# A change to a kernel

A Trainium2 kernel in raw Bass. Each change is traced through the code before it is run; then its result is given, and at the end why.

## The inputs

From the reference program:

~~~python
kernel_name = 'mk_xattn_ffn_d1_seqx_r8_439aa6'
~~~

The reference program's inputs, by name, type and shape:

~~~text
x: float32 [8, 256, 128]
ctx_1024: float32 [8, 512, 128]
L0_xattn_Wq: float32 [128, 128]
L0_xattn_Wk: float32 [128, 128]
L0_xattn_Wv: float32 [128, 128]
L0_xattn_Wo: float32 [128, 128]
L0_ffn_Wg: float32 [8, 128]
L0_ffn_ln_scale: float32 [8, 128]
L0_ffn_ln_bias: float32 [8, 128]
L0_ffn_W1: float32 [8, 128, 32]
L0_ffn_b1: float32 [8, 32]
L0_ffn_W2: float32 [8, 32, 128]
L0_ffn_b2: float32 [8, 128]
~~~

## The kernel

This version passes the check below. Parts that the changes do not touch are left out, as marked.

~~~python
import concourse.bass as bass
from concourse import mybir
from contextlib import ExitStack
F32 = mybir.dt.float32
BF16 = mybir.dt.bfloat16
ALU = mybir.AluOpType
ACT = mybir.ActivationFunctionType
AX = mybir.AxisListType
P = 128
HEADS = 16
LN_EPS = 1e-5
PARTS = 3
GH = 4
DVE_BANKS = 4
def cross_attention_moe(nc, x, ctx, Wq, Wk, Wv, Wo, Wg, ln_scale, ln_bias, W1, b1, W2, b2, out):
    B, N, D = x.shape
    L = ctx.shape[1]
    C = D // HEADS
    NB, LB = N // P, L // P
    GROUPS = HEADS // GH
    BANKS = GH * LB // 2
    KROWS = PARTS * PARTS * C
    TERM = PARTS * C
    E, H = b1.shape
    EH = E * H
    HB = EH // P
    T = B * NB
    SCALE = float(D) ** -0.5
    RING = DVE_BANKS
    LASTG = B * GROUPS
# ... lines 31 to 34 left out
    with ExitStack() as stack:
        def sb(name, shape, dt=F32):
            return stack.enter_context(nc.sbuf_tensor(name, shape, dt))
# ... lines 38 to 41 left out
        ident = sb("ident", [P, P])
        ident_bf = sb("ident_bf", [P, P], BF16)
        w_in = sb("w_in", [P, 4, D])
        w_t = sb("w_t", [P, 4, D])
        x_all = sb("x_all", [P, B, NB, D])
        x2_all = sb("x2_all", [P, B, NB, D])
        ctx_in = sb("ctx_in", [P, LB, D])
        ctx_t = sb("ctx_t", [P, L])
# ... lines 50 to 52 left out
        minus_half = sb("minus_half", [P, T])
        eps = sb("eps", [P, NB])
        zero = sb("zero", [P, 1])
        xn = sb("xn", [P, NB, D])
        xn_t = sb("xn_t", [P, N])
        kf = sb("kf", [P, L])
        qf = sb("qf", [P, N])
        k_rest = sb("k_rest", [P, L])
        q_rest = sb("q_rest", [P, N])
        k_parts = sb("k_parts", [P, PARTS, L], BF16)
        q_parts = sb("q_parts", [P, PARTS, N], BF16)
        k_stack = sb("k_stack", [P, HEADS, L], BF16)
        q_stack = sb("q_stack", [P, HEADS, N], BF16)
        v_ones = sb("v_ones", [P, LB, HEADS, C + 1])
        v_hat = sb("v_hat", [P, GROUPS, GH, LB, 32])
# ... lines 68 to 72 left out
        recip_den = sb("recip_den", [P, NB, GH])
        o_n = sb("o_n", [P, NB, D])
        o_t = sb("o_t", [P, N])
        wg_t = sb("wg_t", [P, E])
        scale_t = sb("scale_t", [P, E])
        bias_t = sb("bias_t", [P, E])
        w1_raw = sb("w1_raw", [P, E, H])
        w1_s = sb("w1_s", [P, E, H])
# ... lines 81 to 94 stand in the diff
        top = sb("top", [P, 4])
# ... lines 96 to 135 stand in the diff
            if not isinstance(value, int) or value > 0:
                eng.wait_ge(semaphore, value)
# ... lines 138 to 157 stand in the diff
            def load_ctx(b):
                sp.dma_start(ctx_in[:, :, :], ctx[b].rearrange("(k p) d -> p k d", p=P)).then_inc(ctx_loaded, 16)
            def heads_of(half):
                return slice(half * HALF, (half + 1) * HALF)
            def load_k(half):
                kd = k_parts_dram.rearrange("b (c h) l -> (b c) h l", h=HEADS)[:, heads_of(half), :]
                for a in range(PARTS):
                    sp.dma_start(k_stack[a * TERM:(a + 1) * TERM, heads_of(half), :], kd).then_inc(half_loaded[half], 16)
            def load_q(half):
                qd = q_parts_dram.rearrange("a b (c h) n -> (a b c) h n", h=HEADS)[:, heads_of(half), :]
                sp.dma_start(q_stack[0:KROWS, heads_of(half), :], qd).then_inc(half_loaded[half], 16)
            def store_k(b):
                sp.wait_ge(k_parts_ready, b + 1)
                sp.dma_start(k_parts_dram.rearrange("b p l -> p b l"), k_parts[:, :, :]).then_inc(k_stored, 16)
                sp.wait_ge(k_stored, (b + 1) * 16)
            def store_q(b):
                sp.wait_ge(q_parts_ready, b + 1)
# ... lines 175 to 182 stand in the diff
                sp.dma_start(x_all[:, b, :, :], x[b].rearrange("(s p) d -> p s d", p=P)).then_inc(x_rest_loaded, 16)
            sp.wait_ge(ctx_transposed, 1)
            load_ctx(1)
            store_k(0)
# ... lines 187 to 191 left out
            with nc.allow_non_contiguous_dma(reason="small weights"):
                sp.dma_start(wg_t[:, :], Wg.rearrange("e d -> d e")).then_inc(small_loaded, 16)
# ... lines 194 to 199 left out
            def batch(b, more):
# ... lines 201 to 203 left out
                sp.wait_ge(half1_loaded, (b + 1) * 16 * LOADS)
                store_k(b + 1)
                sp.wait_ge(scores_ready, (b * GROUPS + 2) * BANKS)
                load_k(0)
                store_q(b + 1)
                load_q(0)
                sp.wait_ge(scores_ready, (b * GROUPS + 4) * BANKS)
                load_k(1)
                load_q(1)
# ... lines 213 to 218 stand in the diff
                             y_sb[:, c % 2, :, :]).then_inc(y_stored[c % 2], 16)
            for stored in y_stored:
                sp.wait_ge(stored, 16 * (T // 8))
# ... lines 222 to 272 stand in the diff
                slot = g
                pool.tensor_tensor(
                    v_hat[:, slot, :, :, 0:C + 1],
                    v_ones[:, :, GH * g:GH * g + GH, :].rearrange("p l h c -> p h l c"),
# ... lines 277 to 328 stand in the diff
                for s in range(NB):
                    dve.bn_aggr(mean_var[:, s, :], stats[:, s, :]).then_inc(moments_ready, 1)
            def x_norm(b):
                dve.wait_ge(moments_ready, 2 * (b + 1))
                dve.wait_ge(rstd_ready, b + 1)
                need(dve, xn_transposed, b)
                for s in range(NB):
                    ins = dve.tensor_scalar(xn[:, s, :], x_all[:, b, s, :], mean_var[:, s, 0:1], rstd[:, s:s + 1],
                                            ALU.subtract, ALU.mult)
                ins.then_inc(xn_ready, 1)
            def copy_ctx_t(b):
                dve.wait_ge(ctx_transposed, b + 1)
                need(dve, v_projected, b)
                dve.tensor_copy(ctx_t[:, :], TB[:, :]).then_inc(ctx_t_ready, 1)
            def copy_k(b):
                dve.wait_ge(k_projected, b + 1)
                need(dve, k_parts_ready, b)
                dve.tensor_copy(kf[:, :], PB[:, :]).then_inc(k_copied, 1)
            def copy_xn_t(b):
                dve.wait_ge(xn_transposed, b + 1)
                need(dve, q_projected, b)
                dve.tensor_copy(xn_t[:, :], TB[:, 0:N]).then_inc(xn_t_ready, 1)
            def copy_q(b):
                dve.wait_ge(q_projected, b + 1)
                need(dve, q_parts_ready, b)
                dve.tensor_scalar(qf[:, :], PB[:, 0:N], SCALE, None, ALU.mult).then_inc(q_copied, 1)
            def copy_v(b):
                dve.wait_ge(v_projected, b + 1)
# ... lines 357 to 375 stand in the diff
                    if k == 3 and live(G - 2):
                        dve.wait_ge(pv_done, G - 1)
                        need(dve, o_transposed, G - 2)
                        dve.tensor_copy(o_sb[:, :], O[:, 0:N]).then_inc(o_copied, 1)
                    if k == 7 and live(G - 2):
                        g2 = (g - 2) % GROUPS
# ... lines 382 to 387 left out
                        dve.tensor_tensor(
                            o_n[:, :, g2 * GH * C:(g2 + 1) * GH * C].rearrange("p s (h c) -> p s h c", h=GH),
                            o_view[:, :, :, 0:C],
                            recip_den[:, :, :].unsqueeze(3).to_broadcast([P, NB, GH, C]),
                            ALU.mult).then_inc(o_normed, 1)
                    if k == 3 and live(G - 1):
                        slot = (g - 1) % GROUPS
# ... lines 395 to 417 stand in the diff
                                dve.wait_ge(o_t_transposed, b)
                                dve.tensor_copy(o_t[:, :], TB[:, 0:N]).then_inc(o_t_copied, 1)
                            if k == 5:
                                dve.wait_ge(wo_projected, b)
# ... lines 422 to 459 stand in the diff
                dve.tensor_tensor(first[:, :, :], logits[:, :, :], top[:, :].unsqueeze(2).to_broadcast([P, 4, E]),
                                  ALU.is_equal).then_inc(first_done, 1)
                dve.wait_ge(first_done, 2 * c + 1)
                dve.tensor_tensor(first[:, :, :], first[:, :, :], order[:, :].unsqueeze(1).to_broadcast([P, 4, E]),
                                  ALU.mult).then_inc(first_done, 1)
# ... lines 465 to 493 stand in the diff
                if not live(G):
                    return
                slot = g
                for k in range(BANKS):
                    act.wait_ge(max_ready, G * BANKS + k + 1)
                    for j in range(2):
                        hq, lb = k // 2, 2 * (k % 2) + j
                        i = hq * LB + lb
                        ins = act.activation(expd[:, slot, hq, lb, :], S[k % RING][:, j * N:(j + 1) * N], ACT.Exp,
                                             bias=neg_max[:, k, j:j + 1], scale=1.0,
# ... lines 504 to 538 stand in the diff
                for s in range(NB):
                    ins = transpose(TB[:, s * P:(s + 1) * P], xn[:, s, :])
                ins.then_inc(xn_transposed, 1)
            def project_q(b):
# ... lines 543 to 557 stand in the diff
                for k in range(BANKS):
                    if live(G):
                        if k == 0 and g == 0:
                            pe.wait_ge(half0_loaded, (b + 1) * 16 * LOADS)
                        if k == 0 and g == GROUPS // 2:
                            pe.wait_ge(half1_loaded, (b + 1) * 16 * LOADS)
                        need(pe, exps_done, G * BANKS + k + 1 - RING)
                        h = GH * g + k // 2
                        for j in range(2):
                            lb = 2 * (k % 2) + j
                            ins = pe.matmul(S[k % RING][:, j * N:(j + 1) * N],
                                            k_stack[0:KROWS, h, lb * P:(lb + 1) * P],
                                            q_stack[0:KROWS, h, :], start=True, stop=True)
                        ins.then_inc(scores_ready, 1)
                    if k == 5 and live(G - 2):
                        pe.wait_ge(o_copied, G - 1)
                        need(pe, o_normed, G - 2)
                        for s in range(NB):
# ... lines 576 to 592 stand in the diff
                            pe.wait_ge(o_normed, G - 2)
                            for s in range(NB):
                                ins = transpose(TB[:, s * P:(s + 1) * P], o_n[:, s, :])
                            ins.then_inc(o_t_transposed, 1)
                        if k == 4:
                            pe.wait_ge(o_t_copied, b)
                            for s in range(NB):
                                ins = pe.matmul(TB[:, s * P:(s + 1) * P], o_t[:, s * P:(s + 1) * P], w_t[:, 3, :],
                                                start=True, stop=True)
                            ins.then_inc(wo_projected, 1)
                    lag = 1 if k >= PV_FROM else 2
                    lb = k - PV_FROM + (lag - 1) * BANKS
                    if lb < LB and live(G - lag):
                        slot = (g - lag) % GROUPS
                        if lb == 0:
                            pe.wait_ge(v_hat_ready, G)
                            need(pe, o_copied, G - 1)
                        for hq in range(GH):
                            ins = pe.matmul(O[32 * hq:32 * hq + 32, 0:N], v_hat[:, slot, hq, lb, :],
                                            expd[:, slot, hq, lb, :], start=(lb == 0), stop=(lb == LB - 1),
# ... lines 613 to 673 stand in the diff
    import numpy as _np
    import concourse.bacc as _bacc
    from concourse import mybir as _mybir
# ... lines 677 to 688 left out
~~~

## The check

Each version is built for the chip and then run in the instruction-level simulator with its race detector on. The run must end, and the outputs must be finite and agree with the reference within bounds. A version can fail by a data race, a semaphore race, a deadlock, NaN or inf, wrong values, a read of memory that it has not written, or a refusal by the build. The simulator fills memory that was never written with NaN and refuses most reads of bytes that still belong to an earlier tile.

## Change 1, to the kernel above

~~~diff
--- before.py
+++ after.py
@@ -81,14 +81,14 @@
         b1_col = sb("b1_col", [P, HB])
         w2_sb = sb("w2_sb", [P, HB, D])
         b2_sb = sb("b2_sb", [E, D])
+        b2_rest = sb("b2_rest", [E, D])
+        b2_split = sb("b2_split", [E, PARTS, D], BF16)
+        b2_parts = sb("b2_parts", [PARTS * E, D], BF16)
         own = sb("own", [P, HB, E])
         ones_e = sb("ones_e", [P, HB, E])
         own_bias = sb("own_bias", [P, HB, E])
         bias_sum = sb("bias_sum", [P, HB])
         hid_bias = sb("hid_bias", [P, HB])
-        fstats = sb("fstats", [P, T, 6])
-        fmv = sb("fmv", [P, T, 2])
-        frow = sb("frow", [P, 6, T])
         xh = sb("xh", [P, 4, D])
         xh_t = sb("xh_t", [P, 2, 512])
         logits = sb("logits", [P, 4, E])
@@ -96,40 +96,44 @@
         first = sb("first", [P, 4, E])
         ftop = sb("ftop", [P, 4])
         order = sb("order", [P, E])
-        onehot = sb("onehot", [P, 4, E], BF16)
+        onehot = sb("onehot", [P, 2, 4, PARTS, E], BF16)
         hid = sb("hid", [P, 2, HB, 512])
         hid_m = sb("hid_m", [P, 2, HB, 512])
-        mask_t = sb("mask_t", [E, 2, 512])
-        mask_bf = sb("mask_bf", [E, 2, 512], BF16)
+        mask_bf = sb("mask_bf", [PARTS * E, 2, 512], BF16)
         expand = sb("expand", [E, HB, P], BF16)
+        stats2 = sb("stats2", [P, NB, 6])
+        mean_var2 = sb("mean_var2", [P, NB, 2])
+        f_tmp = sb("f_tmp", [P, 6, NB])
+        ffn_scale = sb("ffn_scale", [P, B, NB])
+        ffn_mean = sb("ffn_mean", [P, B, NB])
         y_sb = sb("y_sb", [P, 2, 4, D])
         S = [bank(f"scores{i}") for i in range(RING)]
         O = bank("o_acc")
         TB = bank("transposes")
         PB = bank("projections")
         M = bank("mixed")
-        (consts_ready, ident0, w_loaded, x0_loaded, x_rest_loaded, ctx_loaded, small_loaded, w_transposed,
+        (consts_ready, ident_ready, filled, v_filled, ffn_consts, stats2_done, moments2_ready, w_loaded, x0_loaded, x_rest_loaded, ctx_loaded, small_loaded, w_transposed,
          w_ready, stats_done, moments_ready, eps_added, rstd_ready, xn_ready, xn_transposed, xn_t_ready,
          ctx_transposed, ctx_t_ready, k_projected, k_copied, q_projected, q_copied, v_projected, v_copied,
          k_split, q_split, k_parts_ready, q_parts_ready, k_stored, q_stored, half0_loaded, half1_loaded,
          scores_ready, max_ready, exps_done, recip_ready, v_hat_ready, pv_done, o_copied, o_transposed,
          den_ready, o_normed, o_t_transposed, o_t_copied, wo_projected, x2_ready) = [
             sem(n) for n in (
-                "consts_ready ident0 w_loaded x0_loaded x_rest_loaded ctx_loaded small_loaded w_transposed "
+                "consts_ready ident_ready filled v_filled ffn_consts stats2_done moments2_ready w_loaded x0_loaded x_rest_loaded ctx_loaded small_loaded w_transposed "
                 "w_ready stats_done moments_ready eps_added rstd_ready xn_ready xn_transposed xn_t_ready "
                 "ctx_transposed ctx_t_ready k_projected k_copied q_projected q_copied v_projected v_copied "
                 "k_split q_split k_parts_ready q_parts_ready k_stored q_stored half0_loaded half1_loaded "
                 "scores_ready max_ready exps_done recip_ready v_hat_ready pv_done o_copied o_transposed "
                 "den_ready o_normed o_t_transposed o_t_copied wo_projected x2_ready").split()]
-        (f_stats, f_moments, f_small, xh_ready, xh_transposed, xh_t_ready, hid_projected, gelu_done,
+        (f_small, xh_ready, xh_transposed, xh_t_ready, hid_projected, gelu_done,
          logits_projected, logits_copied, top_done, first_done, ftop_done, onehot_ready, masks_projected, mask_t_ready,
          hid_masked, y_projected, y_ready, y_stored0, y_stored1, w1_scaled, bias_projected, bias_masked, bias_summed,
-         hid_bias_ready) = [
+         hid_bias_ready, b2_stage, b2_split_ready, b2_parts_loaded) = [
             sem(n) for n in (
-                "f_stats f_moments f_small xh_ready xh_transposed xh_t_ready hid_projected gelu_done "
+                "f_small xh_ready xh_transposed xh_t_ready hid_projected gelu_done "
                 "logits_projected logits_copied top_done first_done ftop_done onehot_ready masks_projected mask_t_ready "
                 "hid_masked y_projected y_ready y_stored0 y_stored1 w1_scaled bias_projected bias_masked bias_summed "
-                "hid_bias_ready").split()]
+                "hid_bias_ready b2_stage b2_split_ready b2_parts_loaded").split()]
         half_loaded = (half0_loaded, half1_loaded)
         y_stored = (y_stored0, y_stored1)
         def need(eng, semaphore, value):
@@ -138,20 +142,45 @@
         AHEAD = 3
         PV_FROM = 6
         LOOPS = B - 2
-        def schedule(eng, step):
+        SMALL = 8
+        def schedule(eng, step, before=None):
             for G in range(AHEAD):
+                if G == 2 and before is not None:
+                    before()
                 step(G, 0, G)
             with eng.Fori(0, LOOPS) as r:
                 for i in range(AHEAD, AHEAD + GROUPS):
                     step(r * GROUPS + i, r + i // GROUPS, i % GROUPS)
-            for G in range(LOOPS * GROUPS + AHEAD, LASTG + AHEAD):
+            for G in range(LOOPS * GROUPS + AHEAD, LASTG):
                 step(G, G // GROUPS, G % GROUPS)
+        def finish_with(front, back, eng, step):
+            step(LASTG, B, 0)
+            front(0)
+            step(LASTG + 1, B, 1)
+            front(1)
+            step(LASTG + 2, B, 2)
+            back(0)
+            for c in range(2, T // 4):
+                front(c)
+                back(c - 1)
+            back(T // 4 - 1)
         def stages_next(G):
             return not isinstance(G, int) or G // GROUPS + 1 < B
+        def norms_ahead(G):
+            return not isinstance(G, int) or G // GROUPS + 2 < B
         def finishes(G):
             return not isinstance(G, int) or G >= GROUPS
         def live(G):
             return not isinstance(G, int) or 0 <= G < LASTG
+        def split(eng, full, rest, parts, stage_done, ready, b):
+            zeros = zero[0:full.shape[0], :].to_broadcast([full.shape[0], full.shape[1]])
+            eng.tensor_tensor(parts[:, 0, :], full[:, :], zeros, ALU.add).then_inc(stage_done, 1)
+            eng.wait_ge(stage_done, 3 * b + 1)
+            eng.tensor_tensor(rest[:, :], full[:, :], parts[:, 0, :], ALU.subtract).then_inc(stage_done, 1)
+            eng.wait_ge(stage_done, 3 * b + 2)
+            eng.tensor_tensor(parts[:, 1, :], rest[:, :], zeros, ALU.add).then_inc(stage_done, 1)
+            eng.wait_ge(stage_done, 3 * b + 3)
+            eng.tensor_tensor(parts[:, 2, :], rest[:, :], parts[:, 1, :], ALU.subtract).then_inc(ready, 1)
         block = stack.enter_context(nc.Block())
         @block.sync
         def _(sp):
@@ -175,8 +204,8 @@
                 for t in range(PARTS):
                     sp.dma_start(q_parts_dram[:, t].rearrange("a p n -> p a n"), q_parts[:, :, :]).then_inc(q_stored, 16)
                 sp.wait_ge(q_stored, (b + 1) * 16 * PARTS)
+            load_ctx(0)
             sp.dma_start(x_all[:, 0, :, :], x[0].rearrange("(s p) d -> p s d", p=P)).then_inc(x0_loaded, 16)
-            load_ctx(0)
             for i, w in enumerate((Wq, Wk, Wv, Wo)):
                 sp.dma_start(w_in[:, i, :], w).then_inc(w_loaded, 16)
             for b in range(1, B):
@@ -213,6 +242,9 @@
             with sp.Fori(0, B - 2) as b:
                 batch(b, True)
             batch(B - 2, False)
+            sp.wait_ge(b2_split_ready, 1)
+            for a in range(PARTS):
+                sp.dma_start(b2_parts[a * E:(a + 1) * E, :], b2_split[:, a, :]).then_inc(b2_parts_loaded, 16)
             for c in range(T // 4):
                 sp.wait_ge(y_ready, c + 1)
                 sp.dma_start(out[2 * c:2 * c + 2].rearrange("b (s p) d -> p (b s) d", p=P),
@@ -222,51 +254,29 @@
         @block.gpsimd
         def _(pool):
             for m in (ident, ident_bf):
-                pool.memset(m[:, :], 0.0).then_inc(ident0, 1)
-            pool.memset(own[:, :, :], 1.0).then_inc(ident0, 1)
-            pool.memset(expand[:, :, :], 1.0).then_inc(ident0, 1)
+                pool.memset(m[:, :], 0.0).then_inc(filled, 1)
+            pool.wait_ge(filled, 2)
+            for m in (ident, ident_bf):
+                pool.affine_select(out=m[:, :], in_=m[:, :], compare_op=ALU.not_equal, fill=1.0, base=0,
+                                   pattern=[[-1, P]], channel_multiplier=1).then_inc(ident_ready, 1)
             pool.memset(minus_half[:, :], -0.5).then_inc(consts_ready, 1)
             pool.memset(eps[:, :], LN_EPS).then_inc(consts_ready, 1)
             pool.memset(zero[:, :], 0.0).then_inc(consts_ready, 1)
-            pool.memset(v_hat[:, :, :, :, :], 0.0).then_inc(consts_ready, 1)
-            pool.memset(v_ones[:, :, :, :], 1.0).then_inc(consts_ready, 1)
-            for e in range(E):
-                pool.memset(order[:, e:e + 1], float(E - e)).then_inc(consts_ready, 1)
-            pool.wait_ge(ident0, 4)
-            for m in (ident, ident_bf):
-                pool.affine_select(out=m[:, :], in_=m[:, :], compare_op=ALU.not_equal, fill=1.0, base=0,
-                                   pattern=[[-1, P]], channel_multiplier=1).then_inc(consts_ready, 1)
-            pool.affine_select(out=own[:, :, :], in_=own[:, :, :], compare_op=ALU.is_ge, fill=0.0, base=0,
-                               pattern=[[P, HB], [-H, E]], channel_multiplier=1).then_inc(ident0, 1)
-            pool.affine_select(out=expand[:, :, :], in_=expand[:, :, :], compare_op=ALU.is_ge, fill=0.0, base=0,
-                               pattern=[[P, HB], [1, P]], channel_multiplier=-H).then_inc(ident0, 1)
-            pool.wait_ge(ident0, 6)
-            pool.affine_select(out=expand[:, :, :], in_=expand[:, :, :], compare_op=ALU.is_ge, fill=0.0, base=H - 1,
-                               pattern=[[-P, HB], [-1, P]], channel_multiplier=H).then_inc(consts_ready, 1)
-            pool.affine_select(out=own[:, :, :], in_=own[:, :, :], compare_op=ALU.is_ge, fill=0.0, base=H - 1,
-                               pattern=[[-P, HB], [H, E]], channel_multiplier=-1).then_inc(consts_ready, 1)
+            pool.wait_ge(consts_ready, 3)
             def make_rstd(b):
                 pool.wait_ge(moments_ready, 2 * (b + 1))
                 need(pool, xn_ready, b)
                 pool.tensor_tensor(rstd[:, :], mean_var[:, :, 1], eps[:, :], ALU.add).then_inc(eps_added, 1)
                 pool.wait_ge(eps_added, b + 1)
                 pool.tensor_tensor(rstd[:, :], rstd[:, :], minus_half[:, 0:NB], ALU.pow).then_inc(rstd_ready, 1)
-            def split(full, rest, parts, split_sem, ready, stored, stores, b):
-                need(pool, stored, 16 * stores * b)
-                zeros = zero[:, :].to_broadcast([P, full.shape[1]])
-                pool.tensor_tensor(parts[:, 0, :], full[:, :], zeros, ALU.add).then_inc(split_sem, 1)
-                pool.wait_ge(split_sem, 3 * b + 1)
-                pool.tensor_tensor(rest[:, :], full[:, :], parts[:, 0, :], ALU.subtract).then_inc(split_sem, 1)
-                pool.wait_ge(split_sem, 3 * b + 2)
-                pool.tensor_tensor(parts[:, 1, :], rest[:, :], zeros, ALU.add).then_inc(split_sem, 1)
-                pool.wait_ge(split_sem, 3 * b + 3)
-                pool.tensor_tensor(parts[:, 2, :], rest[:, :], parts[:, 1, :], ALU.subtract).then_inc(ready, 1)
             def split_k(b):
                 pool.wait_ge(k_copied, b + 1)
-                split(kf, k_rest, k_parts, k_split, k_parts_ready, k_stored, 1, b)
+                need(pool, k_stored, 16 * b)
+                split(pool, kf, k_rest, k_parts, k_split, k_parts_ready, b)
             def split_q(b):
                 pool.wait_ge(q_copied, b + 1)
-                split(qf, q_rest, q_parts, q_split, q_parts_ready, q_stored, PARTS, b)
+                need(pool, q_stored, 16 * PARTS * b)
+                split(pool, qf, q_rest, q_parts, q_split, q_parts_ready, b)
             def make_v_hat(G, b, g):
                 pool.wait_ge(recip_ready, G + 1)
                 pool.wait_ge(v_copied, b + 1)
@@ -277,52 +287,71 @@
                     recip_sum[:, slot, :].rearrange("p (h l) -> p h l", h=GH).unsqueeze(3)
                     .to_broadcast([P, GH, LB, C + 1]),
                     ALU.mult).then_inc(v_hat_ready, 1)
-            pool.wait_ge(consts_ready, 9 + E)
             make_rstd(0)
-            split_k(0)
+            pool.memset(v_ones[:, :, :, :], 1.0).then_inc(v_filled, 1)
             split_q(0)
+            make_rstd(1)
+            pool.memset(v_hat[:, :, :, :, :], 0.0).then_inc(v_filled, 1)
+            for e in range(E):
+                pool.memset(order[:, e:e + 1], float(E - e)).then_inc(ffn_consts, 1)
+            pool.memset(own[:, :, :], 1.0).then_inc(filled, 1)
+            pool.memset(expand[:, :, :], 1.0).then_inc(filled, 1)
+            pool.wait_ge(filled, 4)
+            pool.affine_select(out=own[:, :, :], in_=own[:, :, :], compare_op=ALU.is_ge, fill=0.0, base=0,
+                               pattern=[[P, HB], [-H, E]], channel_multiplier=1).then_inc(filled, 1)
+            pool.affine_select(out=expand[:, :, :], in_=expand[:, :, :], compare_op=ALU.is_ge, fill=0.0, base=0,
+                               pattern=[[P, HB], [1, P]], channel_multiplier=-H).then_inc(filled, 1)
+            pool.wait_ge(filled, 6)
+            pool.affine_select(out=own[:, :, :], in_=own[:, :, :], compare_op=ALU.is_ge, fill=0.0, base=H - 1,
+                               pattern=[[-P, HB], [H, E]], channel_multiplier=-1).then_inc(ffn_consts, 1)
+            pool.affine_select(out=expand[:, :, :], in_=expand[:, :, :], compare_op=ALU.is_ge, fill=0.0, base=H - 1,
+                               pattern=[[-P, HB], [-1, P]], channel_multiplier=H).then_inc(ffn_consts, 1)
+            pool.wait_ge(v_filled, 2)
+            def ffn_norm(b):
+                mean, var = mean_var2[:, :, 0], mean_var2[:, :, 1]
+                pool.wait_ge(moments2_ready, 2 * (b + 1))
+                half = minus_half[:, 0:NB]
+                done = b * SMALL
+                def chained(out, in0, in1, op):
+                    nonlocal done
+                    done = done + 1
+                    pool.tensor_tensor(out, in0, in1, op).then_inc(f_small, 1)
+                    pool.wait_ge(f_small, done)
+                zeros = zero[:, :].to_broadcast([P, NB])
+                chained(f_tmp[:, 0, :], var, eps[:, :], ALU.add)
+                chained(f_tmp[:, 1, :], f_tmp[:, 0, :], half, ALU.pow)
+                chained(f_tmp[:, 2, :], f_tmp[:, 1, :], f_tmp[:, 1, :], ALU.mult)
+                chained(f_tmp[:, 3, :], f_tmp[:, 2, :], var, ALU.mult)
+                chained(f_tmp[:, 4, :], f_tmp[:, 3, :], eps[:, :], ALU.add)
+                chained(f_tmp[:, 5, :], f_tmp[:, 4, :], half, ALU.pow)
+                chained(ffn_scale[:, b, :], f_tmp[:, 5, :], f_tmp[:, 1, :], ALU.mult)
+                chained(ffn_mean[:, b, :], mean, zeros, ALU.add)
             def step(G, b, g):
                 if live(G - 1):
                     make_v_hat(G - 1, b - 1 if g == 0 else b, (g - 1) % GROUPS)
-                if stages_next(G):
-                    if g == 0:
-                        make_rstd(b + 1)
-                    if g == 1:
-                        split_k(b + 1)
-                    if g == 2:
+                if g == 1 and stages_next(G):
+                    split_k(b + 1)
+                if g == 2:
+                    if stages_next(G):
                         split_q(b + 1)
-            schedule(pool, step)
-            mean, var = fmv[:, :, 0], fmv[:, :, 1]
-            pool.wait_ge(f_moments, T)
-            done = 0
-            def chained(ins):
-                nonlocal done
-                done += 1
-                ins.then_inc(f_small, 1)
-                pool.wait_ge(f_small, done)
-            chained(pool.tensor_scalar(frow[:, 0, :], var, LN_EPS, None, ALU.add))
-            chained(pool.tensor_tensor(frow[:, 1, :], frow[:, 0, :], minus_half[:, :], ALU.pow))
-            chained(pool.tensor_tensor(frow[:, 2, :], frow[:, 1, :], frow[:, 1, :], ALU.mult))
-            chained(pool.tensor_tensor(frow[:, 3, :], frow[:, 2, :], var, ALU.mult))
-            chained(pool.tensor_scalar(frow[:, 4, :], frow[:, 3, :], LN_EPS, None, ALU.add))
-            chained(pool.tensor_tensor(frow[:, 5, :], frow[:, 4, :], minus_half[:, :], ALU.pow))
-            chained(pool.tensor_tensor(frow[:, 0, :], frow[:, 5, :], frow[:, 1, :], ALU.mult))
+                    if finishes(G):
+                        ffn_norm(b - 1)
+                if g == 3 and norms_ahead(G):
+                    make_rstd(b + 2)
+            def split_b2():
+                pool.wait_ge(small_loaded, 7 * 16)
+                split(pool, b2_sb, b2_rest, b2_split, b2_stage, b2_split_ready, 0)
+            schedule(pool, step, split_b2)
+            for G in range(LASTG, LASTG + AHEAD):
+                step(G, B, G % GROUPS)
         @block.vector
         def _(dve):
-            for i in range(4):
-                dve.wait_ge(w_transposed, 4)
-                src = M[:, i * D:(i + 1) * D]
-                dst = w_t[:, i, :]
-                if i < 2:
-                    src = src.rearrange("p (h c) -> p h c", h=HEADS)
-                    dst = dst.rearrange("p (c h) -> p h c", h=HEADS)
-                dve.tensor_copy(dst, src).then_inc(w_ready, 1)
             def x_stats(b):
                 if isinstance(b, int) and b == 0:
                     dve.wait_ge(x0_loaded, 16)
                 else:
                     dve.wait_ge(x_rest_loaded, 16 * (B - 1))
-                    dve.wait_ge(rstd_ready, b)
+                    dve.wait_ge(xn_ready, b)
                 for s in range(NB):
                     dve.bn_stats(stats[:, s, :], x_all[:, b, s, :]).then_inc(stats_done, 1)
             def x_moments():
@@ -357,19 +386,38 @@
                 need(dve, v_hat_ready, b * GROUPS)
                 dve.tensor_copy(v_ones[:, :, :, 0:C],
                                 PB[:, :].rearrange("p (l h c) -> p l h c", l=LB, h=HEADS)).then_inc(v_copied, 1)
+            copy_ctx_t(0)
+            for i in range(4):
+                dve.wait_ge(w_transposed, 4)
+                src = M[:, i * D:(i + 1) * D]
+                dst = w_t[:, i, :]
+                if i < 2:
+                    src = src.rearrange("p (h c) -> p h c", h=HEADS)
+                    dst = dst.rearrange("p (c h) -> p h c", h=HEADS)
+                dve.tensor_copy(dst, src).then_inc(w_ready, 1)
             x_stats(0)
             dve.wait_ge(stats_done, NB)
             x_moments()
+            copy_k(0)
+            dve.wait_ge(consts_ready, 3)
             x_norm(0)
-            copy_ctx_t(0)
-            copy_k(0)
+            dve.wait_ge(k_copied, 1)
+            split(dve, kf, k_rest, k_parts, k_split, k_parts_ready, 0)
             copy_xn_t(0)
             copy_q(0)
+            x_stats(1)
+            dve.wait_ge(stats_done, 2 * NB)
+            x_moments()
+            x_norm(1)
             def step(G, b, g):
                 for k in range(BANKS):
                     if live(G):
-                        if g == 0 and k == 2 and stages_next(G):
-                            dve.wait_ge(stats_done, (b + 2) * NB)
+                        if g == 3 and k == 3 and norms_ahead(G):
+                            dve.wait_ge(stats_done, (b + 3) * NB)
+                        if g == 2 and k == 6 and finishes(G):
+                            dve.wait_ge(x2_ready, b)
+                        if g == 2 and k == 7 and finishes(G):
+                            dve.wait_ge(stats2_done, b * NB)
                         dve.wait_ge(scores_ready, G * BANKS + k + 1)
                         dve.tensor_reduce(neg_max[:, k, :], S[k % RING][:, :].rearrange("p (j n) -> p j n", j=2),
                                           AX.X, ALU.max, negate=True).then_inc(max_ready, 1)
@@ -395,23 +443,23 @@
                         dve.wait_ge(exps_done, G * BANKS)
                         dve.reciprocal(recip_sum[:, slot, :], row_sum[:, slot, :]).then_inc(recip_ready, 1)
                     if g == 0 and live(G):
-                        if k == 1 and stages_next(G):
-                            x_stats(b + 1)
-                        if k == 2 and stages_next(G):
-                            x_moments()
                         if k == 4:
                             copy_v(b)
-                        if stages_next(G):
-                            if k == 5:
-                                copy_ctx_t(b + 1)
-                            if k == 6:
-                                x_norm(b + 1)
+                        if stages_next(G) and k == 6:
+                            copy_ctx_t(b + 1)
+                    if g == 3 and live(G) and norms_ahead(G):
+                        if k == 1:
+                            x_stats(b + 2)
+                        if k == 4:
+                            x_moments()
+                        if k == 6:
+                            x_norm(b + 2)
                     if g == 1 and stages_next(G):
-                        if k == 0:
+                        if k == 2:
                             copy_k(b + 1)
-                        if k == 2:
+                        if k == 4:
                             copy_xn_t(b + 1)
-                        if k == 6:
+                        if k == 7:
                             copy_q(b + 1)
                     if g == 2 and finishes(G):
                             if k == 2:
@@ -422,38 +470,39 @@
                                 dve.tensor_tensor(x2_all[:, b - 1, :, :], x_all[:, b - 1, :, :],
                                                   TB[:, 0:N].rearrange("p (s d) -> p s d", s=NB),
                                                   ALU.add).then_inc(x2_ready, 1)
-            schedule(dve, step)
-            dve.wait_ge(small_loaded, 7 * 16)
-            dve.tensor_tensor(w1_s[:, :, :], w1_raw[:, :, :], scale_t[:, :].unsqueeze(2).to_broadcast([P, E, H]),
-                              ALU.mult).then_inc(w1_scaled, 1)
-            dve.wait_ge(bias_projected, 1)
-            dve.tensor_tensor(own_bias[:, :, :], own[:, :, :],
-                              PB[:, 0:HB * E].rearrange("p (a e) -> p a e", a=HB), ALU.mult).then_inc(bias_masked, 1)
-            dve.wait_ge(bias_masked, 1)
-            dve.tensor_reduce(bias_sum[:, :], own_bias[:, :, :], AX.X, ALU.add).then_inc(bias_summed, 1)
-            dve.wait_ge(bias_summed, 1)
-            dve.tensor_tensor(hid_bias[:, :], bias_sum[:, :], b1_col[:, :], ALU.add).then_inc(hid_bias_ready, 1)
+                            if k == 6:
+                                if not live(G):
+                                    dve.wait_ge(x2_ready, b)
+                                for s in range(NB):
+                                    dve.bn_stats(stats2[:, s, :], x2_all[:, b - 1, s, :]).then_inc(stats2_done, 1)
+                            if k == 7:
+                                if not live(G):
+                                    dve.wait_ge(stats2_done, b * NB)
+                                for s in range(NB):
+                                    dve.bn_aggr(mean_var2[:, s, :], stats2[:, s, :]).then_inc(moments2_ready, 1)
+            def ffn_weights():
+                dve.wait_ge(small_loaded, 7 * 16)
+                dve.wait_ge(ffn_consts, E + 2)
+                dve.tensor_tensor(w1_s[:, :, :], w1_raw[:, :, :], scale_t[:, :].unsqueeze(2).to_broadcast([P, E, H]),
+                                  ALU.mult).then_inc(w1_scaled, 1)
+                dve.wait_ge(bias_projected, 1)
+                dve.tensor_tensor(own_bias[:, :, :], own[:, :, :],
+                                  M[:, 0:HB * E].rearrange("p (a e) -> p a e", a=HB), ALU.mult).then_inc(bias_masked, 1)
+                dve.wait_ge(bias_masked, 1)
+                dve.tensor_reduce(bias_sum[:, :], own_bias[:, :, :], AX.X, ALU.add).then_inc(bias_summed, 1)
+                dve.wait_ge(bias_summed, 1)
+                dve.tensor_tensor(hid_bias[:, :], bias_sum[:, :], b1_col[:, :], ALU.add).then_inc(hid_bias_ready, 1)
             x2_tiles = x2_all[:, :, :, :].rearrange("p b s d -> p (b s) d")
-            dve.wait_ge(x2_ready, B)
-            for t in range(T):
-                dve.bn_stats(fstats[:, t, :], x2_tiles[:, t, :]).then_inc(f_stats, 1)
-            for t in range(T):
-                dve.wait_ge(f_stats, t + 1)
-                dve.bn_aggr(fmv[:, t, :], fstats[:, t, :]).then_inc(f_moments, 1)
-            dve.wait_ge(f_moments, T)
-            dve.wait_ge(f_small, 7)
-            def norm_tiles(c):
+            def front(c):
+                dve.wait_ge(f_small, SMALL * 2 * (c + 1))
                 need(dve, xh_transposed, c)
                 for s in range(4):
                     t = 4 * c + s
-                    ins = dve.tensor_scalar(xh[:, s, :], x2_tiles[:, t, :], fmv[:, t, 0:1], frow[:, 0, t:t + 1],
-                                            ALU.subtract, ALU.mult)
+                    ins = dve.tensor_scalar(xh[:, s, :], x2_tiles[:, t, :], ffn_mean[:, t // NB, t % NB:t % NB + 1],
+                                            ffn_scale[:, t // NB, t % NB:t % NB + 1], ALU.subtract, ALU.mult)
                 ins.then_inc(xh_ready, 1)
-                dve.wait_ge(xh_transposed, c + 1)
-                dve.tensor_copy(xh_t[:, c % 2, :], TB[:, :]).then_inc(xh_t_ready, 1)
-            def route(c):
                 dve.wait_ge(logits_projected, c + 1)
-                dve.tensor_copy(logits[:, :, :], M[:, 0:4 * E].rearrange("p (s e) -> p s e", s=4)).then_inc(logits_copied, 1)
+                dve.tensor_copy(logits[:, :, :], S[2][:, 0:4 * E].rearrange("p (s e) -> p s e", s=4)).then_inc(logits_copied, 1)
                 dve.wait_ge(logits_copied, c + 1)
                 dve.tensor_reduce(top[:, :], logits[:, :, :], AX.X, ALU.max).then_inc(top_done, 1)
                 dve.wait_ge(top_done, c + 1)
@@ -465,29 +514,23 @@
                 dve.wait_ge(first_done, 2 * c + 2)
                 dve.tensor_reduce(ftop[:, :], first[:, :, :], AX.X, ALU.max).then_inc(ftop_done, 1)
                 dve.wait_ge(ftop_done, c + 1)
-                need(dve, masks_projected, 3 * c - 2)
-                dve.tensor_tensor(onehot[:, :, :], first[:, :, :], ftop[:, :].unsqueeze(2).to_broadcast([P, 4, E]),
+                need(dve, masks_projected, 3 * c - 5)
+                dve.tensor_tensor(onehot[:, c % 2, :, :, :],
+                                  first[:, :, :].unsqueeze(2).to_broadcast([P, 4, PARTS, E]),
+                                  ftop[:, :].unsqueeze(2).unsqueeze(3).to_broadcast([P, 4, PARTS, E]),
                                   ALU.is_equal).then_inc(onehot_ready, 1)
-            def mask_hidden(c):
+            def back(c):
                 for a in range(HB):
                     dve.wait_ge(masks_projected, 3 * c + a + 2)
                     dve.wait_ge(gelu_done, 2 * c + a + 1)
                     dve.tensor_tensor(hid_m[:, c % 2, a, :], hid[:, c % 2, a, :], (S[2], S[3])[a][:, :],
                                       ALU.mult).then_inc(hid_masked, 1)
-            def finish(c):
                 dve.wait_ge(y_projected, c + 1)
                 need(dve, y_stored[c % 2], 16 * (c // 2))
                 dve.tensor_tensor(y_sb[:, c % 2, :, :], x2_tiles[:, 4 * c:4 * c + 4, :],
                                   PB[:, :].rearrange("p (s d) -> p s d", s=4), ALU.add).then_inc(y_ready, 1)
-            norm_tiles(0)
-            route(0)
-            for c in range(T // 4):
-                if c + 1 < T // 4:
-                    norm_tiles(c + 1)
-                mask_hidden(c)
-                if c + 1 < T // 4:
-                    route(c + 1)
-                finish(c)
+            schedule(dve, step, ffn_weights)
+            finish_with(front, back, dve, step)
         @block.scalar
         def _(act):
             def step(G, b, g):
@@ -504,35 +547,42 @@
                                              accum_out=row_sum[:, slot, i:i + 1])
                     ins.then_inc(exps_done, 1)
             schedule(act, step)
-            act.wait_ge(hid_bias_ready, 1)
-            for c in range(T // 4):
-                need(act, hid_masked, 2 * (c - 1))
+            def front(c):
+                act.wait_ge(xh_transposed, c + 1)
+                need(act, hid_projected, 2 * (c - 1))
+                act.activation(xh_t[:, c % 2, :], TB[:, :], ACT.Copy).then_inc(xh_t_ready, 1)
+            def back(c):
                 act.wait_ge(masks_projected, 3 * c + 1)
                 need(act, y_projected, c - 1)
-                act.activation(mask_bf[:, c % 2, :], O[0:E, :], ACT.Copy).then_inc(mask_t_ready, 1)
-                act.activation(mask_t[:, c % 2, :], O[0:E, :], ACT.Copy).then_inc(mask_t_ready, 1)
+                act.activation(mask_bf[:, c % 2, :], S[3][0:PARTS * E, :], ACT.Copy).then_inc(mask_t_ready, 1)
+                need(act, hid_masked, 2 * (c - 1))
+                act.wait_ge(hid_bias_ready, 1)
                 for a in range(HB):
                     act.wait_ge(hid_projected, 2 * c + a + 1)
                     act.activation(hid[:, c % 2, a, :], S[a][:, :], ACT.Gelu, bias=hid_bias[:, a:a + 1],
                                    scale=1.0).then_inc(gelu_done, 1)
+            finish_with(front, back, act, step)
         @block.tensor
         def _(pe):
             def transpose(o, i):
                 return pe.transpose(o, i, ident[:, :])
-            pe.wait_ge(consts_ready, 9 + E)
-            for i in range(4):
+            def transpose_weights():
                 pe.wait_ge(w_loaded, 16 * 4)
-                transpose(M[:, i * D:(i + 1) * D], w_in[:, i, :]).then_inc(w_transposed, 1)
+                for i in range(4):
+                    transpose(M[:, i * D:(i + 1) * D], w_in[:, i, :]).then_inc(w_transposed, 1)
             def transpose_ctx(b):
                 pe.wait_ge(ctx_loaded, 16 * (b + 1))
                 need(pe, xn_t_ready, b)
                 for k in range(LB):
                     ins = transpose(TB[:, k * P:(k + 1) * P], ctx_in[:, k, :])
                 ins.then_inc(ctx_transposed, 1)
-            def project_k(b):
+            def project_k(b, half):
                 pe.wait_ge(ctx_t_ready, b + 1)
                 need(pe, v_copied, b)
-                pe.matmul(PB[:, :], w_t[:, 1, :], ctx_t[:, :], start=True, stop=True).then_inc(k_projected, 1)
+                cols = slice(half * L // 2, (half + 1) * L // 2)
+                ins = pe.matmul(PB[:, cols], w_t[:, 1, :], ctx_t[:, cols], start=True, stop=True)
+                if half == 1:
+                    ins.then_inc(k_projected, 1)
             def transpose_xn(b):
                 pe.wait_ge(xn_ready, b + 1)
                 pe.wait_ge(ctx_t_ready, b + 1)
@@ -543,15 +593,19 @@
                 pe.wait_ge(xn_t_ready, b + 1)
                 pe.wait_ge(k_copied, b + 1)
                 pe.matmul(PB[:, 0:N], w_t[:, 0, :], xn_t[:, :], start=True, stop=True).then_inc(q_projected, 1)
-            def project_v(b):
+            def project_v(b, half):
                 pe.wait_ge(q_copied, b + 1)
-                for k in range(LB):
+                for k in range(half * LB // 2, (half + 1) * LB // 2):
                     ins = pe.matmul(PB[:, k * P:(k + 1) * P], ctx_t[:, k * P:(k + 1) * P], w_t[:, 2, :],
                                     start=True, stop=True)
-                ins.then_inc(v_projected, 1)
+                if half == 1:
+                    ins.then_inc(v_projected, 1)
+            pe.wait_ge(ident_ready, 2)
             transpose_ctx(0)
+            transpose_weights()
             pe.wait_ge(w_ready, 4)
-            project_k(0)
+            project_k(0, 0)
+            project_k(0, 1)
             transpose_xn(0)
             project_q(0)
             def step(G, b, g):
@@ -576,17 +630,19 @@
                             ins = transpose(M[:, s * P:(s + 1) * P], o_sb[:, s * P:(s + 1) * P])
                         ins.then_inc(o_transposed, 1)
                     if g == 0 and live(G):
-                        if k == 1:
-                            project_v(b)
+                        if k in (2, 3):
+                            project_v(b, k - 2)
                         if stages_next(G):
-                            if k == 3:
+                            if k == 4:
                                 transpose_ctx(b + 1)
-                            if k == 6:
-                                project_k(b + 1)
                     if g == 1 and stages_next(G):
                         if k == 0:
+                            project_k(b + 1, 0)
+                        if k == 1:
+                            project_k(b + 1, 1)
+                        if k == 3:
                             transpose_xn(b + 1)
-                        if k == 4:
+                        if k == 5:
                             project_q(b + 1)
                     if g == 2 and finishes(G):
                         if k == 1:
@@ -613,61 +669,61 @@
                                             tile_position=(0, 32 * hq))
                         if lb == LB - 1:
                             ins.then_inc(pv_done, 1)
-            schedule(pe, step)
-            pe.wait_ge(small_loaded, 7 * 16)
-            for a in range(HB):
-                ins = pe.matmul(PB[:, a * E:(a + 1) * E],
-                                w1_raw[:, a * (E // HB):(a + 1) * (E // HB), :].rearrange("p e h -> p (e h)"),
-                                bias_t[:, :], start=True, stop=True)
-            ins.then_inc(bias_projected, 1)
-            pe.wait_ge(bias_masked, 1)
-            pe.wait_ge(w1_scaled, 1)
-            pe.wait_ge(x2_ready, B)
-            pe.wait_ge(exps_done, LASTG * BANKS)
-            pe.wait_ge(o_copied, LASTG)
-            def hidden(c):
+            def ffn_weights():
+                pe.wait_ge(small_loaded, 7 * 16)
+                for a in range(HB):
+                    ins = pe.matmul(M[:, a * E:(a + 1) * E],
+                                    w1_raw[:, a * (E // HB):(a + 1) * (E // HB), :].rearrange("p e h -> p (e h)"),
+                                    bias_t[:, :], start=True, stop=True)
+                ins.then_inc(bias_projected, 1)
+                pe.wait_ge(bias_masked, 1)
+            def front(c):
+                if c == 0:
+                    pe.wait_ge(exps_done, LASTG * BANKS)
+                    pe.wait_ge(w1_scaled, 1)
                 pe.wait_ge(xh_ready, c + 1)
                 need(pe, xh_t_ready, c)
+                if c > 2:
+                    pe.wait_ge(x2_ready, B)
                 for s in range(4):
                     ins = transpose(TB[:, s * P:(s + 1) * P], xh[:, s, :])
                 ins.then_inc(xh_transposed, 1)
                 pe.wait_ge(xh_t_ready, c + 1)
-                need(pe, logits_copied, c)
+                need(pe, hid_masked, 2 * (c - 1))
                 for s in range(4):
-                    ins = pe.matmul(M[:, s * E:(s + 1) * E], xh_t[:, c % 2, s * P:(s + 1) * P], wg_t[:, :],
+                    ins = pe.matmul(S[2][:, s * E:(s + 1) * E], xh_t[:, c % 2, s * P:(s + 1) * P], wg_t[:, :],
                                     start=True, stop=True)
                 ins.then_inc(logits_projected, 1)
                 need(pe, gelu_done, 2 * c)
                 for a in range(HB):
                     w1_a = w1_s[:, a * (E // HB):(a + 1) * (E // HB), :].rearrange("p e h -> p (e h)")
                     pe.matmul(S[a][:, :], w1_a, xh_t[:, c % 2, :], start=True, stop=True).then_inc(hid_projected, 1)
-            def masks(c):
+            def back(c):
                 pe.wait_ge(onehot_ready, c + 1)
                 need(pe, hid_masked, 2 * c)
-                need(pe, mask_t_ready, 2 * c)
                 for s in range(4):
-                    ins = pe.matmul(O[0:E, s * P:(s + 1) * P], onehot[:, s, :], ident_bf[:, :], start=True, stop=True)
+                    ins = pe.matmul(S[3][0:PARTS * E, s * P:(s + 1) * P], onehot[:, c % 2, s, :, :].rearrange("p a e -> p (a e)"), ident_bf[:, :],
+                                    start=True, stop=True)
                 ins.then_inc(masks_projected, 1)
-                pe.wait_ge(mask_t_ready, 2 * c + 1)
+                pe.wait_ge(mask_t_ready, c + 1)
+                if c + 1 < T // 4:
+                    pe.wait_ge(logits_copied, c + 2)
                 for a in range(HB):
-                    pe.matmul((S[2], S[3])[a][:, :], expand[:, a, :], mask_bf[:, c % 2, :],
+                    pe.matmul((S[2], S[3])[a][:, :], expand[0:E, a, :], mask_bf[0:E, c % 2, :],
                               start=True, stop=True).then_inc(masks_projected, 1)
-            def down(c):
-                pe.wait_ge(hid_masked, 2 * (c + 1))
-                pe.wait_ge(mask_t_ready, 2 * (c + 1))
                 need(pe, y_ready, c)
+                pe.wait_ge(b2_parts_loaded, 16 * PARTS)
+                for a in range(HB):
+                    pe.wait_ge(hid_masked, 2 * c + a + 1)
                 for s in range(4):
                     o = PB[:, s * D:(s + 1) * D]
                     for a in range(HB):
                         pe.matmul(o, hid_m[:, c % 2, a, s * P:(s + 1) * P], w2_sb[:, a, :], start=(a == 0), stop=False)
-                    ins = pe.matmul(o, mask_t[:, c % 2, s * P:(s + 1) * P], b2_sb[:, :], start=False, stop=True)
+                    ins = pe.matmul(o, mask_bf[0:PARTS * E, c % 2, s * P:(s + 1) * P], b2_parts[0:PARTS * E, :],
+                                    start=False, stop=True)
                 ins.then_inc(y_projected, 1)
-            hidden(0)
-            for c in range(T // 4):
-                masks(c)
-                if c + 1 < T // 4:
-                    hidden(c + 1)
-                down(c)
+            schedule(pe, step, ffn_weights)
+            finish_with(front, back, pe, step)
 _INS = ["x", "ctx_1024", "L0_xattn_Wq", "L0_xattn_Wk", "L0_xattn_Wv", "L0_xattn_Wo", "L0_ffn_Wg",
         "L0_ffn_ln_scale", "L0_ffn_ln_bias", "L0_ffn_W1", "L0_ffn_b1", "L0_ffn_W2", "L0_ffn_b2"]
 def kernel(**inputs):
~~~

### Trace

1. Hunks in order.
- Buffers: b2_rest, b2_split, b2_parts, stats2, mean_var2, f_tmp, ffn_scale and ffn_mean are added. fstats, fmv, frow and mask_t go. onehot and mask_bf grow.
- Semaphores: ident0 gives way to ident_ready, filled, v_filled and ffn_consts. stats2_done, moments2_ready and the b2 trio are new.
- `schedule` stops at LASTG and takes a `before` hook. `finish_with` interleaves the last three steps with `front` and `back`. `split` becomes shared.
- SP: ctx load first; b2_parts loads at the end.
- Pool: constants reordered, split_k(0) moved to DVE, ffn_norm(b) per batch, split_b2 hook.
- DVE: startup order, norms two batches ahead, stats2 at g=2, ffn_weights hook, front/back.
- ScalarE: front copies TB to xh_t; back copies the mask from S[3], then runs Gelu.
- PE: project_k and project_v in halves, new k positions, bias in M, logits in S[2], masks in S[3], front/back.

2. Constants. Pool counts filled to 2 for the identities, 4 after own and expand, and 6 after the first selects; the waits are 2, 4 and 6. ident_ready reaches 2, which PE waits for. consts_ready reaches 3, which Pool and DVE wait for before using minus_half, eps and zero. ffn_consts reaches E+2, the value in DVE's ffn_weights. PE reads expand only after bias_masked, which follows that wait. These agree.

3. Does copy_v(0) overtake the v_ones memset? The memset precedes split_q(0) on Pool. q_parts_ready leads to store_q, load_q, half0_loaded, PE scores at G=0, and only then project_v at k=2. GpSimd queues are strict FIFO per core by the Trainium skill's TensorE page, and completion needs all eight cores, so q_parts_ready implies the memset finished. Closed.

4. k_split now has two incrementing engines. DVE raises it to 3 for batch 0 and waits for each value. Pool's batch 1 starts after k_copied reaches 2, and copy_k(1) has `need(dve, k_parts_ready, b)` with 1. Pool then waits for 4, 5 and 6. The increments are ordered.

5. Norms ahead. Batches 0 and 1 are done before the schedule. At G=3, x_stats(2) waits xn_ready 2; k=3 waits stats_done 6 with NB=2; moments come at k=4; x_norm(2) waits moments_ready 6 and rstd_ready 3. Pool's make_rstd(2) sits in step G=3 after make_v_hat(2), which needs recip_ready 3 from DVE k=3. For a middle r the batch is r+2, at most B-1; the tail G with b=B-2 has norms_ahead false. The counts hold.

6. TB at the moved positions. At g=1, PE transposes xn at k=3 and DVE copies at k=4; project_q at k=5 waits xn_t_ready b+2. The o_n transposes at g=2, k=1 come later on PE. For ctx, g=0 k=4 is copied at k=6, and transpose_xn waits ctx_t_ready b+2. PB: project_k waits v_copied b+1, project_q waits k_copied, project_v waits q_copied. No gap appears.

7. ffn_norm has eight chained operations, matching SMALL=8, with waits 8b+1 to 8b+8. moments2_ready is 2b after the g=2 step of batch b. M for the bias is written before the G=2 step, and `pe.wait_ge(bias_masked, 1)` guards the o_sb transposes that follow. b2_parts is loaded before SP waits for any y_ready, and b2_split_ready comes from the hook before G=2. These close.

8. Now the tail order, identical on DVE, ScalarE and PE: step(LASTG), front(0), step(LASTG+1), front(1), step(LASTG+2), back(0), then front(2), back(1) and so on. Formerly PE ran `hidden(0)`, `masks(0)`, `hidden(1)`, `down(0)`, so masks(0) preceded hidden(1). Question: does any front(1) wait need work that only back(0) releases?

9. PE front(0): exps_done and w1_scaled arrive; xh_ready 1 comes from DVE once f_small is 16. The transposes go to TB, ScalarE front(0) copies them, xh_t_ready becomes 1, and the logits go to S[2]. `need(pe, gelu_done, 2 * c)` has value 0 and emits nothing. Two hidden matmuls raise hid_projected to 2. DVE copies the logits and reaches onehot_ready 1. Front(0) finishes everywhere.

10. PE front(1): xh_ready 2 and xh_t_ready 2 are met, since ScalarE front(1) has `need(act, hid_projected, 0)`, which is empty. `need(pe, hid_masked, 0)` is empty too. Logits go out. Then `need(pe, gelu_done, 2 * c)` with c=1 is a real wait for gelu_done >= 2, protecting S[0] and S[1].

11. Who increments gelu_done? Only the Gelu activations in ScalarE's `back`. For c=0 that block begins with `act.wait_ge(masks_projected, 3 * c + 1)`, value 1, then the mask_bf copy from S[3], and only then the two Gelus. The wait sits on the same queue ahead of the Gelus, and ScalarE is strict FIFO by the Trainium skill's TensorE page.

12. Who increments masks_projected? Only PE's `back`, first in `ins.then_inc(masks_projected, 1)` after the S[3] matmuls of back(0). On PE this stands after front(1) and step(LASTG+2). PE stops in front(1) at gelu_done 0 against 2, before the second hidden pair, and never issues those matmuls.

13. Is there another source? bias_projected is a different semaphore, no ScalarE step issues Gelu, and steps with G at or above LASTG return at once there. The bound on chunks does not avoid it: front(1) is issued unconditionally. The cycle is PE front(1) on gelu_done, ScalarE back(0) on masks_projected, PE back(0) behind PE front(1).

14. Remaining places: the onehot slot wait 3c-5 matches back(c-2)'s first increment, and the S[2] reuse pair (logits_copied c+2, hid_masked 2(c-1)) is consistent. mask_bf rows 0 to PARTS*E are all written by one activation before the b2 matmul reads them. Nothing here fails sooner.

15. Weighing: startup, pipelined norms, splits and bank reuse are ordered as printed. The wait cycle in the tail is met on every schedule once front(1) is reached, and leaves DVE and SP waiting as well. The forecast is a deadlock.

Verdict before the run: it deadlocks (chance of passing: 3 in 100).

### Result

The version deadlocked.

~~~text
DeadlockException: Deadlock detected!
simulate(): machine quiescent with 48 timeline(s) still parked — deadlock:
  core 0 I-1019: parked on SemWait { wait: SyncWait { sync_type: semaphore, id: 147, ant_name: Some("o_t_transposed"), wait_mode: sem_ge_imm, wait_value: Some(8), wait_reg: None }, receive_overhead_ns: 7 }
  core 0 I-1484: parked on SemWait { wait: SyncWait { sync_type: semaphore, id: 163, ant_name: Some("masks_projected"), wait_mode: sem_ge_imm, wait_value: Some(1), wait_reg: None }, receive_overhead_ns: 8 }
  core 0 I-168: parked on SemWait { wait: SyncWait { sync_type: semaphore, id: 167, ant_name: Some("y_ready"), wait_mode: sem_ge_imm, wait_value: Some(1), wait_reg: None }, receive_overhead_ns: 0 }
  core 0 I-2293: parked on SemWait { wait: SyncWait { sync_type: semaphore, id: 156, ant_name: Some("gelu_done"), wait_mode: sem_ge_imm, wait_value: Some(2), wait_reg: None }, receive_overhead_ns: 29 }
[cut]
~~~

## Trying a fix

Steps 10 to 13 found this fault: I-2293's `gelu_done` 2 is PE's wait in front(1), and I-1484's `masks_projected` 1 is ScalarE's in back(0). I-1019's `o_t_transposed` 8 and I-168's `y_ready` 1 follow. Moving the Gelus into ScalarE's `front` serves every chunk.

~~~diff
--- before.py
+++ after.py
@@ -552,8 +552,4 @@
                 need(act, hid_projected, 2 * (c - 1))
                 act.activation(xh_t[:, c % 2, :], TB[:, :], ACT.Copy).then_inc(xh_t_ready, 1)
-            def back(c):
-                act.wait_ge(masks_projected, 3 * c + 1)
-                need(act, y_projected, c - 1)
-                act.activation(mask_bf[:, c % 2, :], S[3][0:PARTS * E, :], ACT.Copy).then_inc(mask_t_ready, 1)
                 need(act, hid_masked, 2 * (c - 1))
                 act.wait_ge(hid_bias_ready, 1)
@@ -562,4 +558,8 @@
                     act.activation(hid[:, c % 2, a, :], S[a][:, :], ACT.Gelu, bias=hid_bias[:, a:a + 1],
                                    scale=1.0).then_inc(gelu_done, 1)
+            def back(c):
+                act.wait_ge(masks_projected, 3 * c + 1)
+                need(act, y_projected, c - 1)
+                act.activation(mask_bf[:, c % 2, :], S[3][0:PARTS * E, :], ACT.Copy).then_inc(mask_t_ready, 1)
             finish_with(front, back, act, step)
         @block.tensor
~~~

PE's front(c) then waits only for Gelus of front(c-1), which need no mask. In ScalarE's front(2), `hid_masked` 2 comes from DVE's back(0), issued earlier on every queue; front(3) needs back(1) likewise. The slots of `hid` keep their guard, and the counts are unchanged. The main risk is a race or wrong value late in the tail that the deadlock hid; the printed bank handovers give no sign of one. Chance of passing: 87 in 100.

The patched version passed the check.

The check passed, which confirms the cure in the simulator; the patched version was not run on a chip. All waits stay. The mask copy of `back(c - 1)` now stands behind the Gelus of `front(c)`. The forecast's "which need no mask" is false for the Gelus of `front(2)` and `front(3)`: their `need(act, hid_masked, 2 * (c - 1))` rests on masks of `back(0)` and `back(1)`, both issued earlier. PE's `front` also has waits besides `gelu_done`.

## Why change 1 failed

Each queue is held in program order at an unmet wait, as the code and the message show. Before the change PE issued `masks(0)` ahead of `hidden(1)`, so ScalarE's mask wait in front of its Gelus was harmless. The same waits would hang a chip: the Trainium skill's page on debugging hangs lists an unsatisfiable set of semaphore waits as a cause. The chip was not run.

The trace in hindsight. Steps 10 to 12 decided it, and they hold. The parked DVE wait is in keeping with step 15's claim that DVE is left waiting. Step 7 is wrong on one point: SP only issues the `b2_parts` loads before its first `y_ready` wait, and `pe.wait_ge(b2_parts_loaded, 16 * PARTS)` is what holds their reader until they land. Recounting gives `3c-5` as the first increment of `back(c-2)`, 6 for `stats_done` at G=3, and eight chained operations. The result settles the cycle; the closures in steps 2 to 7 and 14 are supported together, none of them alone, by the patched version, which keeps those lines and passes in the simulator.

To carry over. When a per-chunk tail is split into `front` and `back` halves and interleaved, write out every engine's order for as many chunks as the slots and waits reach back. Then check that no wait leads, through the other engines' waits and queue order, back to an instruction that stands behind it on its own queue.
